# A change to a kernel

A Trainium2 kernel in raw Bass. Each change is traced through the code before it is run; then its result is given, and at the end why.

## The inputs

The reference program's inputs, by name, type and shape:

~~~text
x: float32 [32, 32, 256]
ctx_512: float32 [32, 257, 128]
L0_xattn_Wq: float32 [256, 256]
L0_xattn_bq: float32 [256]
L0_xattn_Wk: float32 [128, 256]
L0_xattn_bk: float32 [256]
L0_xattn_Wv: float32 [128, 256]
L0_xattn_bv: float32 [256]
L0_xattn_Wo: float32 [256, 256]
L0_xattn_bo: float32 [256]
L0_attn_gain: float32 []
L0_attn_w_q: float32 [256, 256]
L0_attn_w_k: float32 [256, 256]
L0_attn_w_v: float32 [256, 256]
L0_attn_w_o: float32 [256, 256]
L0_ffn_gate_w: float32 [8, 256]
L0_ffn_beta: float32 [8]
L0_ffn_gate_proj_w: float32 [8, 256, 512]
L0_ffn_up_proj_w: float32 [8, 256, 512]
L0_ffn_down_proj_w: float32 [8, 512, 256]
L0_ffn_shared_gate_w: float32 [1, 256, 512]
L0_ffn_shared_up_w: float32 [1, 256, 512]
L0_ffn_shared_down_w: float32 [1, 512, 256]
~~~

## The kernel

This version passes the check below. Parts that the changes do not touch are left out, as marked.

~~~python
import concourse.bass as bass
from concourse import mybir
from contextlib import ExitStack
F32 = mybir.dt.float32
F32R = mybir.dt.float32r
F16 = mybir.dt.float16
I32 = mybir.dt.int32
U32 = mybir.dt.uint32
ALU = mybir.AluOpType
ACT = mybir.ActivationFunctionType
AX = mybir.AxisListType
B, S, E = 32, 32, 256
LK, C = 257, 128
H, D = 16, 16
NE, M = 8, 512
P = 128
TOK = B * S
NT = TOK // P
SPT = P // S
G = 4
UW = 65
VP = 66
WW = 264
WD = WW + 16
TILES = (2 * TOK + NE * (P - 1)) // P
LN_EPS = 1e-5
MP_EPS = 1e-4
MP_MIX = 0.5 / (0.5 ** 2 + 0.5 ** 2) ** 0.5
ATT_SHIFT = -20.0
VW = S + 1
EARLY = 6
SPANS = ((0, 4), (4, 6), (6, 8))
FAR = 16384.0
RW = E + 8
NR = 4
NV = 6
W4T = 3
def perceiver_kernel(nc, a, out, xs_dram, u_dram):
    ctx = ExitStack()
    with ctx:
        def sb(name, shape, dt=F32, stack=ctx):
            return stack.enter_context(nc.sbuf_tensor(name, shape, dt))
        def sem(name):
            return ctx.enter_context(nc.semaphore(name))
        quad = ctx.enter_context(nc.psum_tensor("quad", [P, 4, 512], F32))
        bank = [quad[:, i, :] for i in range(4)] + [ctx.enter_context(nc.psum_tensor(f"bank{i}", [P, 512], F32)) for i in range(4, 8)]
        ident = sb("ident", [P, P])
        ident16 = sb("ident16", [P, P], F16)
        head_mask = sb("head_mask", [P, 8, 16])
        tri = sb("tri", [P, P])
        far_f = [sb(f"far_f{i}", [P, P]) for i in range(2)]
        far = [sb(f"far{i}", [P, P], F16) for i in range(2)]
        ones = sb("ones", [P, P])
        iota_i = sb("iota_i", [P, 32], I32)
        iota_f = sb("iota_f", [P, 32])
        eps_ln = sb("eps_ln", [P, 1])
        shift_c = sb("shift_c", [P, 1])
        x = sb("x", [P, NT, E])
        xrows = sb("xrows", [P, NT, RW])
        xn = xrows[:, :, 0:E]
        pad_row = sb("pad_row", [P, RW])
        xnT = sb("xnT", [P, 2, TOK])
        acc = sb("acc", [P, NT, E])
        ln_st = sb("ln_st", [P, NT, 6])
        ln_mv = sb("ln_mv", [P, NT, 2])
        ln_rs = sb("ln_rs", [P, NT])
        wq = sb("wq", [P, 2, E])
        wk = sb("wk", [P, E])
        wv = sb("wv", [P, E])
        wo = sb("wo", [P, 2, E])
        bqkv = sb("bqkv", [P, 3, 2])
        mask4 = sb("mask4", [P, 4])
        bo = sb("bo", [P, E])
        gain = sb("gain", [P, 1])
        gwT = sb("gwT", [P, 2, NE])
        beta = sb("beta", [P, NE])
        w4T = sb("w4T", [P, 2, 4, E])
        sa = ExitStack()
        vT = sb("vT", [P, 2, B, VW], F32, sa)
        sq = [sb(f"sq{i}", [P, 512], F32, sa) for i in range(2)]
        ss = sb("ss", [P, NT, 32], F32, sa)
        rn = sb("rn", [P, NT, 32], F32, sa)
        rw = sb("rw", [P, NT, H], F32, sa)
        rden = [sb(f"rden{i}", [P, 8], F32, sa) for i in range(2)]
        qk = sb("qk", [P, NT, 512], F32, sa)
        wraw = qk[:, 0:4, :].rearrange("p w (o n) -> p w o n", o=2)
# ... lines 87 to 105 left out
        bo_f = sb("bo_f", [P, E], F32, sa)
        wss = sb("wss", [P, 4, 2], F32, sa)
        wsc = sb("wsc", [P, 4, 2], F32, sa)
        sa.close()
        sc = ExitStack()
        wdn = sb("wdn", [P, NE, 4, E], F32, sc)
        xrow = [sb(f"xrow{i}", [P, RW], F32, sc) for i in range(NR)]
        ghit = [sb(f"ghit{i}", [P, 2], F32, sc) for i in range(2)]
        gsel = [sb(f"gsel{i}", [P, 1], F32, sc) for i in range(NR)]
        xT = [sb(f"xT{i}", [P, 2, P], F32, sc) for i in range(2)]
        sg = [sb(f"sg{i}", [P, M], F32, sc) for i in range(2)]
        hid = [sb(f"hid{i}", [P, M], F32, sc) for i in range(2)]
        hT = [sb(f"hT{i}", [P, 4, P], F32, sc) for i in range(2)]
        yrow = [sb(f"yrow{i}", [P, E], F32, sc) for i in range(2)]
        lg = sb("lg", [P, NT, NE], F32, sc)
        sel = sb("sel", [P, NT, NE], F32, sc)
        top = sb("top", [P, NT, 8], F32, sc)
        tidx = sb("tidx", [P, NT, 8], U32, sc)
        tix = sb("tix", [P, 2, NT], F32, sc)
# ... lines 125 to 128 left out
        before = sb("before", [P, NE, NT + 1], F32, sc)
# ... lines 130 to 133 left out
        ntile = sb("ntile", [P, NE], F32, sc)
        tend = sb("tend", [P, NE + 1], F32, sc)
        cmpj = sb("cmpj", [P, 24, NE], F32, sc)
        te_f = sb("te_f", [P, 24], F32, sc)
        te_i = sb("te_i", [P, 24], I32, sc)
        sl_f = sb("sl_f", [P, 2, NT], F32, sc)
        sl_i = sb("sl_i", [P, 2, NT], I32, sc)
        sb("spacer", [P, 640], F32, sc)
        wgu = sb("wgu", [P, NE, 2, 2, M], F32, sc)
        sgu = sb("sgu", [P, 2, 2, M], F32, sc)
        sdn = sb("sdn", [P, 4, E], F32, sc)
        sc.close()
        def s_(names):
            return [sem(n) for n in names.split()]
        ld_x, ld_w, ld_m, ld_b, ld_s, ld_e, ld_d, xs_pad = s_("ld_x ld_w ld_m ld_b ld_s ld_e ld_d xs_pad")
        ld_x0, ld_q, ld_k, ld_v, ld_g = s_("ld_x0 ld_q ld_k ld_v ld_g")
        ld_c = s_("ld_c0 ld_c1")
        pool_k, pool_c, dve_c, act_c = s_("pool_k pool_c dve_c act_c")
        ln_rows, vt_ones = s_("ln_rows vt_ones")
        n2_stat, n2_dev, n2_rows, N2_ps, n2_out = s_("n2_stat n2_dev n2_rows N2_ps n2_out")
        n3_stat, n3_dev, n3_rows, N3_ps, n3_out = s_("n3_stat n3_dev n3_rows N3_ps n3_out")
        res_bias = sem("res_bias")
# ... lines 156 to 165 left out
        VL_ps, vl_out, cat_ok, CC_ps, cc_out, WO_ps, x2_ok, x2_st, BO_ps, bo_ok = s_("VL_ps vl_out cat_ok CC_ps cc_out WO_ps x2_ok x2_st BO_ps bo_ok")
        eps_ok, w4_dev, den_ok = s_("eps_ok w4_dev den_ok")
        QK_ps, qk_out, sq_ok, ss_ok, rt_ok, VT_ps, vt_out = s_("QK_ps qk_out sq_ok ss_ok rt_ok VT_ps vt_out")
        qn_ok, SB_ps, exb, far_ok, OB_ps, o_out, W2_ps, x3_ok = s_("qn_ok SB_ps exb far_ok OB_ps o_out W2_ps x3_ok")
        LG_ps, both_ok, RK_ps, gl_ok, ge_ok, te_ok, slot_ok, scat = s_("LG_ps both_ok RK_ps gl_ok ge_ok te_ok slot_ok scat")
        row_in = s_("row_in0 row_in1 row_in2 row_in3")
        g_hit, g_sel, added, info_ok = s_("g_hit g_sel added info_ok")
        XT_ps, xt_out, G_ps, GU_ps, silu_ok, hid_ok, HT_ps, ht_out, Y_ps, y_out = s_("XT_ps xt_out G_ps GU_ps silu_ok hid_ok HT_ps ht_out Y_ps y_out")
        stored = sem("stored")
        N_BIAS = 3
        x_rows = a["x"].rearrange("b s e -> (b s) e").rearrange("(t p) e -> p t e", p=P)
        out_rows = out[0:TOK, :].rearrange("(t p) e -> p t e", p=P)
        def diag(t):
            return wide[t % 2][:, :].rearrange("p (h c) -> p h c", h=4)[:, :, 0:4 * UW].rearrange("p h (g c) -> p g h c", c=UW)[:, :, :, 0:D]
        def sums(t):
            rows = wide[t % 2][:, 0:4 * WW].rearrange("p (h c) -> p h c", h=4)
            return rows[:, :, 0:4 * UW].rearrange("p h (g c) -> p g h c", c=UW)[:, :, :, UW - 1], rows[:, :, 4 * UW:WW].rearrange("p h g -> p g h")
        def wait(eng, s, v):
            if not isinstance(v, int) or v > 0:
                eng.wait_ge(s, v)
        def heads(v):
            return v.rearrange("p (h d) -> p h d", d=D)
        def pair(p):
            return slice(2 * p * P, (2 * p + 2) * P)
        def qk_bank(t):
            return bank[(0, 1, 2, 0, 5, 6, 6, 7)[t]]
        def vt_bank(p):
            return bank[(3, 3, 7, 6)[p]]
        def w2_bank(t):
            return bank[7 if t == 0 else 6 + t % 2]
        with nc.Block() as block:
            @block.sync
            def _(sp):
                def context(g):
                    sp.dma_start(cT[g % 2][:, :, :], a["ctxT"][g]).then_inc(ld_c[g % 2], 16)
# ... lines 201 to 213 left out
                def turn(n):
                    wait(sp, U_ps, n - 2)
                    for h in range(2):
                        sp.wait_ge(p_los, 2 * n + h + 1)
                        sp.dma_start(pT[n % 3][:, h, :, :], p16[n % 2][:, h, :, :, :].rearrange("p a g k -> p (a g k)"),
                                     transpose=True).then_inc(turned[n % 3], 16)
                def attended(t):
                    for j in range(4):
                        sp.wait_ge(un_out[j], 16 * (t + 1))
                    wait(sp, cat_ok, t - 1)
                    sp.dma_start(wide[t % 2][:, 0:4 * WW], u_dram[t].rearrange("(r h) c -> r (h c)", h=4)).then_inc(wide_in[t % 2], 16)
                turn(0)
# ... lines 226 to 238 left out
                sp.wait_ge(WO_ps, NT)
                sp.dma_start(sgu[:, 0, :, :], a["L0_ffn_shared_gate_w"].rearrange("a (k p) m -> p (a k) m", p=P)).then_inc(ld_s, 16)
                sp.dma_start(sgu[:, 1, :, :], a["L0_ffn_shared_up_w"].rearrange("a (k p) m -> p (a k) m", p=P)).then_inc(ld_s, 16)
                sp.dma_start(sdn[:, :, :], a["L0_ffn_shared_down_w"].rearrange("a (k p) n -> p (a k) n", p=P)).then_inc(ld_s, 16)
                sp.wait_ge(pool_k, 3)
                sp.dma_start(xs_dram.rearrange("(j p) e -> p j e", p=P),
                             pad_row[:, :].rearrange("p (a e) -> p a e", a=1).to_broadcast([P, TILES, RW])).then_inc(xs_pad, 16)
                for e in range(NE):
                    sp.dma_start(wgu[:, e, 0, :, :], a["L0_ffn_gate_proj_w"][e].rearrange("(k p) m -> p k m", p=P)).then_inc(ld_e, 16)
                    sp.dma_start(wgu[:, e, 1, :, :], a["L0_ffn_up_proj_w"][e].rearrange("(k p) m -> p k m", p=P)).then_inc(ld_e, 16)
                sp.wait_ge(W2_ps, NT)
                for e in range(NE):
                    sp.dma_start(wdn[:, e, :, :], a["L0_ffn_down_proj_w"][e].rearrange("(k p) n -> p k n", p=P)).then_inc(ld_d, 16)
                def rows_in(n):
                    sp.dma_start(xrow[n % NR][:, :], xs_dram[n * P:(n + 1) * P, :]).then_inc(row_in[n % NR], 16)
                for t in range(NT):
                    sp.wait_ge(y_out, t + 1)
                    sp.dma_start(out_rows[:, t, :], acc[:, t, :]).then_inc(stored, 16)
                    if t == NT // 2:
# ... lines 258 to 268 left out
            def _(pool):
                links = [0]
                def link(ins):
                    links[0] += 1
                    ins.then_inc(pool_c, 1)
                    pool.wait_ge(pool_c, links[0])
# ... lines 275 to 281 left out
                link(pool.affine_select(out=head_mask[:, :, :], in_=head_mask[:, :, :], compare_op=ALU.is_ge, fill=0.0,
                                        base=15, pattern=[[16, 8], [0, 16]], channel_multiplier=-1))
                pool.tensor_tensor(out=mask4[:, :], in0=head_mask[:, 0:4, 0], in1=head_mask[:, 4:8, 0], op=ALU.add).then_inc(mask_ok, 1)
                for i in range(NV):
                    for v, one in ((v_hi, 1.0), (v_lo, 0.0)):
# ... lines 287 to 296 left out
                link(pool.memset(xrows[:, :, E:RW], 0.0))
                pool.iota(xrows[:, :, E:E + 1].bitcast(I32), pattern=[[P, NT], [0, 1]], base=0, channel_multiplier=1).then_inc(pool_k, 1)
                link(pool.memset(pad_row[:, :], 0.0))
                pool.iota(pad_row[:, E:E + 1].bitcast(I32), pattern=[[1, 1]], base=TOK, channel_multiplier=1).then_inc(pool_k, 1)
                def split(n, h):
                    h2 = slice(2 * h, 2 * h + 2)
                    pool.wait_ge(exps, 4 * n + 2 * h + 2)
                    if h == 0 and n >= 2:
                        pool.wait_ge(turned[(n - 2) % 3], 32 * ((n - 2) // 3 + 1))
                    pool.tensor_scalar(out=p16[n % 2][:, h, 0, :, :], in0=prob[n % 4][:, h2, 0:256], scalar1=1.0, scalar2=0.0,
                                       op0=ALU.mult, op1=ALU.add).then_inc(p_his, 1)
                    pool.wait_ge(p_his, 2 * n + h + 1)
                    pool.tensor_tensor(out=p16[n % 2][:, h, 1, :, :], in0=prob[n % 4][:, h2, 0:256], in1=p16[n % 2][:, h, 0, :, :],
                                       op=ALU.subtract).then_inc(p_los, 1)
                def bias(t):
                    pool.wait_ge(ln_rows, t + 1)
                    pool.tensor_tensor(out=x[:, t, :], in0=x[:, t, :], in1=bo_f[:, :], op=ALU.add).then_inc(res_bias, 1)
                def far_factor(i, step):
                    head = far_f[i][:, :].rearrange("p (n k) -> p n k", n=8)
# ... lines 316 to 325 left out
                for n in range(B):
                    t, j = divmod(n, 4)
                    split(n, 0)
                    split(n, 1)
                    wait(pool, un_out[j], 16 * t)
                    pool.tensor_copy(un[j][:, 4 * UW:WW], prob[n % 4][:, :, 256:257].rearrange("p g a -> p (g a)")).then_inc(p_last, 1)
                    if n == 3:
                        pool.wait_ge(ld_g, 32)
                        pool.tensor_copy(clb[:, :, :], clT[:, :].rearrange("p (b a) -> p b a", a=1).to_broadcast([P, B, S])).then_inc(cl_ok, 1)
                    if n in (8, 9):
                        pool.wait_ge(w4_rt, 1)
                        for w in (2 * n - 16, 2 * n - 15):
                            for o in range(2):
                                pool.tensor_scalar(out=wraw[:, w, o, :], in0=wraw[:, w, o, :], scalar1=wsc[:, w, o:o + 1], scalar2=1.0,
                                                   op0=ALU.mult, op1=ALU.mult).then_inc(w4_n, 1)
                    if 6 <= n < 26:
                        far_factor((n - 6) // 10, (n - 6) % 10)
# ... lines 343 to 348 left out
                pool.wait_ge(slot_ok, 1)
                pool.wait_ge(xs_pad, 16)
                pool.wait_ge(info_ok, 1)
                for t in range(NT):
                    for r in range(2):
                        pool.indirect_dma_start(xs_dram, bass.IndirectOffsetOnAxis(ap=sl_i[:, r, t:t + 1], axis=0),
                                                xrows[:, t, :], None).then_inc(scat, 16)
                pool.wait_ge(stored, 16 * NT)
                for n in range(TILES):
                    pool.wait_ge(y_out, NT + n + 1)
                    wait(pool, added, 16 * n)
                    pool.indirect_dma_start(out, bass.IndirectOffsetOnAxis(ap=xrow[n % NR][:, E:E + 1].bitcast(I32), axis=0),
                                            yrow[n % 2][:, :], None, compute_op=ALU.add).then_inc(added, 16)
            @block.scalar
            def _(act):
                def copy(o, i):
                    return act.activation(o, i, ACT.Copy)
                def deviation(done, signal, i, span):
                    tiles = slice(*span)
                    act.wait_ge(done, i + 1)
                    act.activation(ln_rs[:, tiles], ln_mv[:, tiles, 1], ACT.Sqrt, bias=eps_ln[:, 0:1]).then_inc(signal, 1)
                def n2_out_(p):
                    act.wait_ge(N2_ps, p + 1)
                    copy(xnT[:, :, pair(p)], bank[6][:, :].rearrange("p (k n) -> p k n", k=2)).then_inc(n2_out, 1)
                def n3_out_(p):
                    act.wait_ge(N3_ps, p + 1)
                    copy(xnT[:, :, pair(p)], bank[2 + p % 2][:, :].rearrange("p (k n) -> p k n", k=2)).then_inc(n3_out, 1)
                def qk_out_(t):
                    act.wait_ge(QK_ps, t + 1)
                    wait(act, ss_ok, t - 1)
                    act.activation(sq[t % 2][:, :], qk_bank(t)[:, :], ACT.Square).then_inc(sq_ok, 1)
                    copy(qk[:, t, :], qk_bank(t)[:, :]).then_inc(qk_out, 1)
                def vt_out_(p):
                    act.wait_ge(VT_ps, p + 1)
                    copy(vT[:, :, 8 * p:8 * p + 8, 0:S], vt_bank(p)[:, :].rearrange("p (h b s) -> p h b s", h=2, b=8)).then_inc(vt_out, 1)
                def root(g):
                    act.wait_ge(ss_ok, 4 * g + 4)
                    act.activation(rn[:, 4 * g:4 * g + 4, :], ss[:, 4 * g:4 * g + 4, :], ACT.Sqrt).then_inc(rt_ok, 1)
                def weights_(t):
                    act.wait_ge(SB_ps, t + 1)
                    if t == 0:
                        act.wait_ge(p_los, 2 * B)
                        act.wait_ge(p_last, B)
                    elif t >= 4:
                        act.wait_ge(OB_ps, t - 3)
                    act.activation(prob[t % 4][:, :, 0:256], quad[:, :, 0:256], ACT.Exp, bias=shift_c[:, 0:1]).then_inc(exb, 1)
                def first_norm(i, tiles):
                    act.wait_ge(ln1_stat, i + 1)
                    act.activation(ln_rs[:, tiles], ln_mv[:, tiles, 1], ACT.Sqrt, bias=eps_ln[:, 0:1]).then_inc(ln1_dev, 1)
                def k_out(m, f):
                    act.wait_ge((K0_ps, K1_ps)[f], m + 1)
                    wait(act, S_ps, 2 * (m - 3) + f + 1)
                    act.activation(kT[m % 3][:, f, :], bank[6 + f][:, 0:LK], ACT.Identity, bias=bqkv[:, 1, f:f + 1]).then_inc((k0_out, k1_out)[f], 1)
                def v_hi_(m):
                    act.wait_ge(V_ps, m + 1)
                    wait(act, U_ps, m - NV + 1)
                    copy(v_hi[m % NV][:, :, :, 0:64].rearrange("p t g d -> p (t g) d"), bank[5][:, :].rearrange("p (n d) -> p n d", d=64)).then_inc(v_his, 1)
                def lnt_out_(t):
                    act.wait_ge(LNT_ps, t + 1)
                    copy(xnT[:, :, t * P:(t + 1) * P], bank[4][:, 0:2 * P].rearrange("p (k n) -> p k n", k=2)).then_inc(lnt_out, 1)
                def cc_out_(t):
                    act.wait_ge(CC_ps, t + 1)
                    copy(ccT[t % 2][:, :, :], bank[4][:, 0:2 * P].rearrange("p (k n) -> p k n", k=2)).then_inc(cc_out, 1)
                def exp_(m, h):
                    act.wait_ge(mx, 2 * m + h + 1)
                    if h == 0:
                        wait(act, p_los, 2 * (m - 3))
                        wait(act, p_last, m - 3)
                    for g in (2 * h, 2 * h + 1):
                        act.activation(prob[m % 4][:, g, :], quad[:, g, 0:LK], ACT.Exp, bias=negmax[m % 4][:, g:g + 1]).then_inc(exps, 1)
                def u_out_(n):
                    act.wait_ge(U_ps, n + 1)
                    wait(act, un_out[n % 4], 16 * (n // 4))
                    copy(un[n % 4][:, 0:4 * UW], bank[7][:, 0:4 * UW]).then_inc(u_out, 1)
                act.wait_ge(eps_ok, 1)
                first_norm(0, slice(0, 1))
# ... lines 425 to 446 left out
                for n in range(B - 3):
# ... lines 448 to 471 left out
                    if t in (W4T, W4T + 1) and j < 2:
                        i = 2 * (t - W4T) + j
                        act.wait_ge(w4_ps, i + 1)
                        copy(w4T[:, i % 2, 2 * (i // 2):2 * (i // 2) + 2, :], bank[4][:, :].rearrange("p (w o) -> p w o", w=2)).then_inc(w4_ok, 1)
                    u_out_(n)
                    if n == B - 5:
# ... lines 478 to 514 left out
                n3_out_(3)
                def silu(q):
                    s = q % 2
                    act.wait_ge(G_ps, q + 1)
                    wait(act, hid_ok, q - 1)
                    act.activation(sg[s][:, :], bank[2 * s][:, :], ACT.Silu).then_inc(silu_ok, 1)
                def hidden(q):
                    act.wait_ge(HT_ps, q + 1)
                    wait(act, Y_ps, q - 1)
                    copy(hT[q % 2][:, :, :], bank[5][:, :].rearrange("p (k n) -> p k n", k=4)).then_inc(ht_out, 1)
                silu(0)
                for q in range(NT - 1):
                    silu(q + 1)
                    hidden(q)
                    if q == 0:
                        act.wait_ge(gl_ok, 1)
                        act.activation(gate[:, :, :], gate[:, :, :], ACT.Exp, scale=-1.0).then_inc(ge_ok, 1)
                hidden(NT - 1)
                silu(NT)
                for q in range(NT, NT + TILES):
                    if q + 1 < NT + TILES:
                        silu(q + 1)
                    hidden(q)
            @block.vector
            def _(dve):
                links = [0]
                def link(ins):
                    links[0] += 1
                    ins.then_inc(dve_c, 1)
                    dve.wait_ge(dve_c, links[0])
                def tt(o, i0, i1, op):
                    return dve.tensor_tensor(out=o, in0=i0, in1=i1, op=op)
                def first_stats(tiles):
                    for t in tiles:
                        last = dve.bn_stats(ln_st[:, t, :], x[:, t, :])
                    link(last)
                    for t in tiles:
                        last = dve.bn_aggr(ln_mv[:, t, :], ln_st[:, t, :])
                    last.then_inc(ln1_stat, 1)
                def first_norm(i, span):
                    dve.wait_ge(ln1_dev, i + 1)
                    link(dve.reciprocal(ln_rs[:, span], ln_rs[:, span]))
                def masked_q(t):
                    dve.wait_ge(Q_ps, t + 1)
                    wait(dve, S_ps, 8 * (t - 1))
                    for f in range(2):
                        dve.scalar_tensor_tensor(out=qm[t % 2][:, f, :, :, :].rearrange("p b q h -> p (b q) h"),
                                                 in0=bank[4][:, f * P:(f + 1) * P].rearrange("p (q a) -> p q a", a=1).to_broadcast([P, P, 4]),
                                                 scalar=bqkv[:, 0, f:f + 1],
                                                 in1=mask4[:, :].rearrange("p (a h) -> p a h", a=1).to_broadcast([P, P, 4]),
                                                 op0=ALU.add, op1=ALU.mult).then_inc(qm_ok, 1)
                def v_lo_(m):
                    dve.wait_ge(v_his, m + 1)
                    tt(v_lo[m % NV][:, :, :, 0:64].rearrange("p t g d -> p (t g) d"), bank[5][:, :].rearrange("p (n d) -> p n d", d=64),
                       v_hi[m % NV][:, :, :, 0:64].rearrange("p t g d -> p (t g) d"), ALU.subtract).then_inc(v_los, 1)
                def max_(m, h):
                    dve.wait_ge(S_ps, 2 * m + h + 1)
                    dve.tensor_reduce(negmax[m % 4][:, 2 * h:2 * h + 2], quad[:, 2 * h:2 * h + 2, 0:LK], axis=AX.X, op=ALU.max,
                                      negate=True).then_inc(mx, 1)
                def sums_(t):
                    dve.wait_ge(wide_in[t % 2], 16 * (t // 2 + 1))
                    total, plast = sums(t)
                    link(tt(den[t % 2][:, :, :], total, plast, ALU.add))
                    dve.reciprocal(den[t % 2][:, :, :], den[t % 2][:, :, :]).then_inc(den_ok, 1)
                def last_key(t):
                    dve.wait_ge(VL_ps, t + 1)
                    tt(cat[t % 2][:, :].rearrange("p (g h d) -> p g h d", g=G, h=4), bank[4][:, 0:E].rearrange("p (g h d) -> p g h d", g=G, h=4),
                       sums(t)[1].rearrange("p g (h a) -> p g h a", a=1).to_broadcast([P, G, 4, D]), ALU.mult).then_inc(vl_out, 1)
                def cat_(t):
                    c4 = cat[t % 2][:, :].rearrange("p (g h d) -> p g h d", g=G, h=4)
                    dve.wait_ge(vl_out, t + 1)
                    dve.wait_ge(den_ok, t + 1)
                    link(tt(c4, c4, diag(t), ALU.add))
                    tt(c4, c4, den[t % 2][:, :, :].rearrange("p g (h a) -> p g h a", a=1).to_broadcast([P, G, 4, D]), ALU.mult).then_inc(cat_ok, 1)
                def x2_(t):
                    dve.wait_ge(WO_ps, t + 1)
                    dve.wait_ge(res_bias, t + 1)
                    tt(x[:, t, :], x[:, t, :], bank[4][:, 0:E], ALU.add).then_inc(x2_ok, 1)
                def x2_stats(t):
                    dve.wait_ge(x2_ok, t + 1)
                    dve.bn_stats(ln_st[:, t, :], x[:, t, :]).then_inc(x2_st, 1)
                def first_rows(t):
                    dve.tensor_scalar(out=xn[:, t, :], in0=x[:, t, :], scalar1=ln_mv[:, t, 0:1], scalar2=ln_rs[:, t:t + 1],
                                      op0=ALU.subtract, op1=ALU.mult).then_inc(ln_rows, 1)
                def gather(span, signal):
                    for t in range(*span):
                        last = dve.bn_aggr(ln_mv[:, t, :], ln_st[:, t, :])
                    last.then_inc(signal, 1)
                def invert(i, signal, span):
                    tiles = slice(*span)
                    dve.wait_ge(signal, i + 1)
                    link(dve.reciprocal(ln_rs[:, tiles], ln_rs[:, tiles]))
                def norm_rows(t, signal):
                    dve.tensor_scalar(out=xn[:, t, :], in0=x[:, t, :], scalar1=ln_mv[:, t, 0:1], scalar2=ln_rs[:, t:t + 1],
                                      op0=ALU.subtract, op1=ALU.mult).then_inc(signal, 1)
                def ss_(t):
                    dve.wait_ge(sq_ok, t + 1)
                    dve.tensor_reduce(ss[:, t, :], sq[t % 2][:, :].rearrange("p (h d) -> p h d", d=D), axis=AX.X, op=ALU.add).then_inc(ss_ok, 1)
                def scales(g):
                    r = rn[:, 4 * g:4 * g + 4, :]
                    dve.wait_ge(rt_ok, g + 1)
                    link(dve.tensor_scalar(out=r, in0=r, scalar1=D ** -0.5, scalar2=MP_EPS, op0=ALU.mult, op1=ALU.add))
                    link(dve.reciprocal(r, r))
                    link(dve.scalar_tensor_tensor(out=rw[:, 4 * g:4 * g + 4, :], in0=r[:, :, 0:H], scalar=S ** -0.5, in1=r[:, :, H:2 * H],
                                                  op0=ALU.mult, op1=ALU.mult))
                def qn_(t):
                    dve.wait_ge(qk_out, t + 1)
                    tt(heads(qk[:, t, 0:E]), heads(qk[:, t, 0:E]), rw[:, t, :].rearrange("p (h a) -> p h a", a=1).to_broadcast([P, H, D]),
                       ALU.mult).then_inc(qn_ok, 1)
                def o_(t):
                    dve.wait_ge(OB_ps, t + 1)
                    blk = bank[5 - t % 2][:, 0:8 * VW].rearrange("p (n v) -> p n v", n=8)
                    link(dve.reciprocal(rden[t % 2][:, :], blk[:, :, S]))
                    tt(oT[:, :, t * P:(t + 1) * P].rearrange("p h (b s) -> p h b s", b=4), blk[:, :, 0:S].rearrange("p (h b) s -> p h b s", h=2),
                       rden[t % 2][:, :].rearrange("p (h b a) -> p h b a", h=2, a=1).to_broadcast([P, 2, 4, S]), ALU.mult).then_inc(o_out, 1)
                def x3_(t):
                    dve.wait_ge(W2_ps, t + 1)
                    link(tt(xn[:, t, :], xn[:, t, :], w2_bank(t)[:, 0:E], ALU.add))
                    dve.scalar_tensor_tensor(out=x[:, t, :], in0=xn[:, t, :], scalar=MP_MIX, in1=x[:, t, :], op0=ALU.mult,
                                             op1=ALU.add).then_inc(x3_ok, 1)
                def x3_stats(t):
                    dve.wait_ge(x3_ok, t + 1)
                    last = dve.bn_stats(ln_st[:, t, :], x[:, t, :])
                    if t in (3, 5, 7):
                        link(last)
# ... lines 640 to 793 left out
                link(last)
                tt(both[:, :, :], oh[:, 0, :, :], oh[:, 1, :, :], ALU.add).then_inc(both_ok, 1)
                for r in range(2):
                    last = tt(tmp[:, r, :, :], oh[:, r, :, :], lg[:, :, :], ALU.mult)
                link(last)
                dve.tensor_reduce(gate[:, :, :], tmp[:, :, :, :], axis=AX.X, op=ALU.add).then_inc(gl_ok, 1)
                def up(q):
                    s = q % 2
                    dve.wait_ge(silu_ok, q + 1)
                    dve.wait_ge(GU_ps, q + 1)
                    wait(dve, HT_ps, q - 1)
                    tt(hid[s][:, :], sg[s][:, :], bank[2 * s + 1][:, :], ALU.mult).then_inc(hid_ok, 1)
                link(dve.memset(cz[:, :, 0:1], 0.0))
                link(dve.memset(cm[:, :, :], 1.0))
# ... lines 808 to 831 left out
                dve.tensor_copy(xrows[:, :, E + 1:E + 3], tidx[:, :, 0:2])
                dve.reciprocal(xrows[:, :, E + 3:E + 5].rearrange("p t r -> p r t"), gate[:, :, :]).then_inc(info_ok, 1)
                link(tt(cmpj[:, :, :], iota_f[:, 0:24].rearrange("p (j a) -> p j a", a=1).to_broadcast([P, 24, NE]),
                        tend[:, 1:NE + 1].rearrange("p (a e) -> p a e", a=1).to_broadcast([P, 24, NE]), ALU.is_ge))
                link(dve.tensor_reduce(te_f[:, :], cmpj[:, :, :], axis=AX.X, op=ALU.add))
                dve.tensor_scalar(out=te_i[:, :], in0=te_f[:, :], scalar1=float(NE - 1), scalar2=None, op0=ALU.min).then_inc(te_ok, 1)
                def xt_(k):
                    dve.wait_ge(XT_ps, k + 1)
                    row = xrow[k % NR]
                    dve.scalar_tensor_tensor(out=ghit[k % 2][:, :], in0=row[:, E + 1:E + 3], scalar=te_f[:, k:k + 1], in1=row[:, E + 3:E + 5],
                                             op0=ALU.is_equal, op1=ALU.mult).then_inc(g_hit, 1)
                    dve.tensor_copy(xT[k % 2][:, :, :], bank[4][:, 0:256].rearrange("p (k n) -> p k n", k=2)).then_inc(xt_out, 1)
                    dve.wait_ge(g_hit, k + 1)
                    dve.tensor_reduce(gsel[k % NR][:, :], ghit[k % 2][:, :], axis=AX.X, op=ALU.add).then_inc(g_sel, 1)
                def y_(q):
                    s = q % 2
                    dve.wait_ge(Y_ps, q + 1)
                    if q < NT:
                        tt(acc[:, q, :], x[:, q, :], bank[6 + s][:, 0:E], ALU.add).then_inc(y_out, 1)
                    else:
                        k = q - NT
                        wait(dve, added, 16 * (k - 1))
                        dve.wait_ge(g_sel, k + 1)
                        dve.tensor_scalar(out=yrow[s][:, :], in0=bank[6 + s][:, 0:E], scalar1=gsel[k % NR][:, 0:1], scalar2=None,
                                          op0=ALU.mult).then_inc(y_out, 1)
                y_(0)
                for q in range(1, NT - 1):
                    up(q + 1)
                    y_(q)
                y_(NT - 1)
                xt_(0)
                xt_(1)
                up(NT)
                for k in range(TILES):
                    if k + 2 < TILES:
                        xt_(k + 2)
                    if k + 1 < TILES:
                        up(NT + k + 1)
                    y_(NT + k)
            @block.tensor
            def _(pe):
                def mm(o, l, r, first=True, last=True):
                    return pe.matmul(o, l, r, start=first, stop=last)
                def k_(m, f):
                    if f == 0:
                        if m % 4 == 0:
                            pe.wait_ge(ld_c[m // 4 % 2], 16 * (m // 8 + 1))
                        wait(pe, k0_out, m)
                    elif m < 5:
                        wait(pe, k1_out, m)
                    else:
                        pe.wait_ge(u_out, m - 4)
                    mm(bank[6 + f][:, 0:LK], wk[:, f * P:(f + 1) * P], cT[m // 4 % 2][:, m % 4, :]).then_inc((K0_ps, K1_ps)[f], 1)
                def v_(m):
                    wait(pe, v_los, m)
                    for kt in range(2):
                        last = mm(bank[5][:, kt * E:(kt + 1) * E], cT[m // 4 % 2][:, m % 4, kt * P:(kt + 1) * P], wv[:, :])
                    last.then_inc(V_ps, 1)
                def s_(m, h):
                    t, j = divmod(m, 4)
                    pe.wait_ge((k0_out, k1_out)[h], m + 1)
                    if j == 0:
                        pe.wait_ge(qm_ok, 2 * t + h + 1)
                    if m > 0:
                        pe.wait_ge(exps, 4 * (m - 1) + 2 * h + 2)
                    for r in range(2):
                        rows = slice(64 * r, 64 * r + 64)
                        last = mm(quad[:, 2 * h + r, 0:LK], qm[t % 2][rows, h, j, :, :].rearrange("p q h -> p (q h)"), kT[m % 3][rows, h, :])
                    last.then_inc(S_ps, 1)
                def u_(n):
                    pe.wait_ge(turned[n % 3], 32 * (n // 3 + 1))
                    pe.wait_ge(v_los, n + 1)
                    pe.wait_ge(k1_out, min(n + 5, B))
                    wait(pe, u_out, n)
                    for g in range(G):
                        h, r = divmod(g, 2)
# ... lines 908 to 913 left out
                def lnt_(t):
                    pe.wait_ge(ln_rows, t + 1)
                    for f in range(2):
                        last = pe.transpose(bank[4][:, f * P:(f + 1) * P], xn[:, t, f * P:(f + 1) * P], ident[:, :])
                    last.then_inc(LNT_ps, 1)
                def q_(t):
                    pe.wait_ge(lnt_out, t + 1)
                    for f in range(2):
                        for k in range(2):
                            last = mm(bank[4][:, f * P:(f + 1) * P], wq[:, k, f * P:(f + 1) * P], xnT[:, k, t * P:(t + 1) * P], k == 0, k == 1)
                    last.then_inc(Q_ps, 1)
                def w4_(i):
                    half, k = divmod(i, 2)
                    pe.wait_ge(w4_n, 8)
                    for w in range(2):
                        for o in range(2):
                            last = pe.transpose(bank[4][:, w * E + o * P:w * E + (o + 1) * P], wraw[:, 2 * half + w, o, k * P:(k + 1) * P], ident[:, :])
                    last.then_inc(w4_ps, 1)
                def vl_(t):
                    pe.wait_ge(cl_ok, 1)
                    mm(bank[4][:, 0:E], clb[:, 4 * t:4 * t + 4, :].rearrange("f b s -> f (b s)"), wv[:, :]).then_inc(VL_ps, 1)
                def cc_(t):
                    pe.wait_ge(cat_ok, t + 1)
                    for f in range(2):
                        last = pe.transpose(bank[4][:, f * P:(f + 1) * P], cat[t % 2][:, f * P:(f + 1) * P], ident[:, :])
                    last.then_inc(CC_ps, 1)
                def wo_(t):
                    pe.wait_ge(cc_out, t + 1)
                    for k in range(2):
                        last = mm(bank[4][:, 0:E], ccT[t % 2][:, k, :], wo[:, k, :], k == 0, k == 1)
                    last.then_inc(WO_ps, 1)
# ... lines 945 to 986 left out
                def transposed(dst, p):
                    for k in range(2):
                        for i in range(2):
                            last = pe.transpose(dst[:, (2 * k + i) * P:(2 * k + i + 1) * P], xn[:, 2 * p + i, k * P:(k + 1) * P], ident[:, :])
                    return last
                def n2_(p):
                    pe.wait_ge(n2_rows, 2 * p + 2)
                    if p == 0:
                        pe.wait_ge(k0_out, B)
                    else:
                        pe.wait_ge(n2_out, p)
                    transposed(bank[6], p).then_inc(N2_ps, 1)
# ... lines 999 to 1066 left out
                def n3_(p):
                    pe.wait_ge(n3_rows, 2 * p + 2)
                    if p == 0:
                        pe.wait_ge(exb, NT)
                    elif p > 1:
                        pe.wait_ge(n3_out, p - 1)
                    transposed(bank[2 + p % 2], p).then_inc(N3_ps, 1)
                def lg_(t):
                    pe.wait_ge(n3_out, t // 2 + 1)
                    if t == 0:
                        pe.wait_ge(ld_g, 32)
                        pe.wait_ge(o_out, NT)
                    for k in range(2):
                        last = mm(bank[4][:, t * NE:(t + 1) * NE], xnT[:, k, t * P:(t + 1) * P], gwT[:, k, :], k == 0, k == 1)
                    if t == NT - 1:
                        last.then_inc(LG_ps, 1)
                te = {}
                def expert(k):
                    te[k] = pe.value_load(te_i[0:1, k:k + 1], min_val=0, max_val=NE - 1)
                def up_half(q, n):
                    s = q % 2
                    if n == 0:
                        wait(pe, silu_ok, q - 1)
                        if q >= NT:
                            pe.wait_ge(xt_out, q - NT + 1)
                    else:
                        wait(pe, hid_ok, q - 1)
                    for k in range(2):
                        if q < NT:
                            l, r = xnT[:, k, q * P:(q + 1) * P], sgu[:, n, k, :]
                        else:
                            l = xT[s][:, k, :]
                            r = wgu[:, bass.ds(te[q - NT], 1), n, k, :].rearrange("p a m -> p (a m)")
                        last = mm(bank[2 * s + n][:, :], l, r, k == 0, k == 1)
                    last.then_inc(G_ps if n == 0 else GU_ps, 1)
                def hidden(q):
                    pe.wait_ge(hid_ok, q + 1)
                    wait(pe, ht_out, q)
                    for k in range(4):
                        last = pe.transpose(bank[5][:, k * P:(k + 1) * P], hid[q % 2][:, k * P:(k + 1) * P], ident[:, :])
                    last.then_inc(HT_ps, 1)
                def down(q):
                    s = q % 2
                    pe.wait_ge(ht_out, q + 1)
                    wait(pe, y_out, q - 1)
                    for k in range(4):
                        if q < NT:
                            r = sdn[:, k, :]
                        else:
                            r = wdn[:, bass.ds(te[q - NT], 1), k, :].rearrange("p a m -> p (a m)")
                        last = mm(bank[6 + s][:, 0:E], hT[s][:, k, :], r, k == 0, k == 3)
                    last.then_inc(Y_ps, 1)
                def rows(k):
                    pe.wait_ge(row_in[k % NR], (k // NR + 1) * 16)
                    wait(pe, xt_out, k)
                    for f in range(2):
                        last = pe.transpose(bank[4][:, f * P:(f + 1) * P], xrow[k % NR][:, f * P:(f + 1) * P], ident[:, :])
                    last.then_inc(XT_ps, 1)
# ... lines 1125 to 1228 left out
                lg_(6)
                lg_(7)
                up_half(0, 1)
                pe.wait_ge(both_ok, 1)
                mm(bank[4][:, 64:128], ones[:, :], both[:, :, :].rearrange("p t e -> p (t e)"))
                mm(bank[4][:, 128:192], tri[:, :], both[:, :, :].rearrange("p t e -> p (t e)")).then_inc(RK_ps, 1)
                for q in range(NT - 1):
                    up_half(q + 1, 0)
                    hidden(q)
                    up_half(q + 1, 1)
                    down(q)
                hidden(NT - 1)
                down(NT - 1)
                pe.wait_ge(te_ok, 1)
                expert(0)
                rows(0)
                rows(1)
                pe.wait_ge(ld_e, 16 * 2 * NE)
                up_half(NT, 0)
                expert(1)
                up_half(NT, 1)
                pe.wait_ge(ld_d, 16 * NE)
                for k in range(TILES):
                    q = NT + k
                    if k + 1 < TILES:
                        up_half(q + 1, 0)
                    if k + 2 < TILES:
                        expert(k + 2)
                    hidden(q)
                    if k + 2 < TILES:
                        rows(k + 2)
                    if k + 1 < TILES:
                        up_half(q + 1, 1)
                    down(q)
_INS = ['x', 'L0_xattn_Wq', 'L0_xattn_Wk', 'L0_xattn_Wv', 'L0_xattn_Wo', 'L0_xattn_bo', 'L0_attn_gain', 'L0_attn_w_q', 'L0_attn_w_k', 'L0_attn_w_v', 'L0_attn_w_o',
        'L0_ffn_beta', 'L0_ffn_gate_proj_w', 'L0_ffn_up_proj_w', 'L0_ffn_down_proj_w',
        'L0_ffn_shared_gate_w', 'L0_ffn_shared_up_w', 'L0_ffn_shared_down_w']
def kernel(**inputs):
    import numpy as _np
    import concourse.bacc as _bacc
    from concourse import mybir as _mybir
    from concourse.bass_utils import run_bass_kernel_spmd as _run
    nc = _bacc.Bacc("TRN2", target_bir_lowering=False, num_devices=1)
# ... lines 1272 to 1278 left out
    for name, v in given.items():
# ... lines 1280 to 1283 left out
        aps[name] = nc.dram_tensor(f"in_{name}", v.shape, _mybir.dt.from_np(v.dtype), kind="ExternalInput").ap()
    out = nc.dram_tensor("out_0", (TOK + P, E), F32, kind="ExternalOutput").ap()
    xs = nc.dram_tensor("routed_rows", [TILES * P, RW], F32).ap()
    attended = nc.dram_tensor("attended", [NT, 4 * P, WW], F32).ap()
# ... lines 1288 to 1291 left out
~~~

## The check

Each version is built for the chip and then run in the instruction-level simulator with its race detector on. The run must end, and the outputs must be finite and agree with the reference within bounds. A version can fail by a data race, a semaphore race, a deadlock, NaN or inf, wrong values, a read of memory that it has not written, or a refusal by the build. The simulator fills memory that was never written with NaN and refuses most reads of bytes that still belong to an earlier tile. The race detector takes semaphore waits and drains, with what follows from them, as order. Queue order serves between TensorE's matmuls and transposes, except in the row-tile case below; on another engine it does not order a compute instruction's write after an earlier compute instruction's read, whatever the distance. It also counts as data races, when nothing orders them, two engines on one PSUM bank and 32-partition quadrant, reads included; two matmuls from different row tiles of one tiling mode into one bank and quadrant; and two Pool instructions in which different Q7 cores both read or both write the same 16 partitions, the cores being counted from each operand's start partition. A wait on an engine's compute instruction covers its earlier compute instructions. Most reads of SBUF or PSUM bytes last written under another tensor's name are refused, padding included.

## Change 1, to the kernel above

~~~diff
--- before.py
+++ after.py
@@ -55,11 +55,7 @@
         iota_f = sb("iota_f", [P, 32])
         eps_ln = sb("eps_ln", [P, 1])
         shift_c = sb("shift_c", [P, 1])
-        x = sb("x", [P, NT, E])
-        xrows = sb("xrows", [P, NT, RW])
-        xn = xrows[:, :, 0:E]
         pad_row = sb("pad_row", [P, RW])
-        xnT = sb("xnT", [P, 2, TOK])
         acc = sb("acc", [P, NT, E])
         ln_st = sb("ln_st", [P, NT, 6])
         ln_mv = sb("ln_mv", [P, NT, 2])
@@ -74,7 +70,12 @@
         gain = sb("gain", [P, 1])
         gwT = sb("gwT", [P, 2, NE])
         beta = sb("beta", [P, NE])
-        w4T = sb("w4T", [P, 2, 4, E])
+        st = ExitStack()
+        w4T = sb("w4T", [P, 2, 4, E], F32, st)
+        xnT = sb("xnT", [P, 2, TOK], F32, st)
+        x = sb("x", [P, NT, E], F32, st)
+        xrows = sb("xrows", [P, NT, RW], F32, st)
+        xn = xrows[:, :, 0:E]
         sa = ExitStack()
         vT = sb("vT", [P, 2, B, VW], F32, sa)
         sq = [sb(f"sq{i}", [P, 512], F32, sa) for i in range(2)]
@@ -112,7 +113,8 @@
         xrow = [sb(f"xrow{i}", [P, RW], F32, sc) for i in range(NR)]
         ghit = [sb(f"ghit{i}", [P, 2], F32, sc) for i in range(2)]
         gsel = [sb(f"gsel{i}", [P, 1], F32, sc) for i in range(NR)]
-        xT = [sb(f"xT{i}", [P, 2, P], F32, sc) for i in range(2)]
+        xh = [sb(f"xh{i}", [P, 2, P], F32R, sc) for i in range(2)]
+        xl = [sb(f"xl{i}", [P, 2, P], F32R, sc) for i in range(2)]
         sg = [sb(f"sg{i}", [P, M], F32, sc) for i in range(2)]
         hid = [sb(f"hid{i}", [P, M], F32, sc) for i in range(2)]
         hT = [sb(f"hT{i}", [P, 4, P], F32, sc) for i in range(2)]
@@ -140,9 +142,18 @@
         sl_i = sb("sl_i", [P, 2, NT], I32, sc)
         sb("spacer", [P, 640], F32, sc)
         wgu = sb("wgu", [P, NE, 2, 2, M], F32, sc)
-        sgu = sb("sgu", [P, 2, 2, M], F32, sc)
         sdn = sb("sdn", [P, 4, E], F32, sc)
+        sg_only = ExitStack()
+        sgu = sb("sgu", [P, 2, 2, M], F32, sg_only)
+        sg_only.close()
+        wl1 = sb("wl1", [P, 2, 2, M], F32R, sc)
         sc.close()
+        st.close()
+        sr = ExitStack()
+        wh = [sb(f"wh{i}", [P, 2, 2, M], F32R, sr) for i in range(2)]
+        sb("spacer2", [P, NT, E], F32, sr)
+        wl = [sb("wl0", [P, 2, 2, M], F32R, sr), wl1]
+        sr.close()
         def s_(names):
             return [sem(n) for n in names.split()]
         ld_x, ld_w, ld_m, ld_b, ld_s, ld_e, ld_d, xs_pad = s_("ld_x ld_w ld_m ld_b ld_s ld_e ld_d xs_pad")
@@ -172,6 +183,7 @@
         g_hit, g_sel, added, info_ok = s_("g_hit g_sel added info_ok")
         XT_ps, xt_out, G_ps, GU_ps, silu_ok, hid_ok, HT_ps, ht_out, Y_ps, y_out = s_("XT_ps xt_out G_ps GU_ps silu_ok hid_ok HT_ps ht_out Y_ps y_out")
         stored = sem("stored")
+        wh_g, wh_u, wl_g, wl_u, xh_ok = s_("wh_g wh_u wl_g wl_u xh_ok")
         N_BIAS = 3
         x_rows = a["x"].rearrange("b s e -> (b s) e").rearrange("(t p) e -> p t e", p=P)
         out_rows = out[0:TOK, :].rearrange("(t p) e -> p t e", p=P)
@@ -522,19 +534,39 @@
                     act.wait_ge(HT_ps, q + 1)
                     wait(act, Y_ps, q - 1)
                     copy(hT[q % 2][:, :, :], bank[5][:, :].rearrange("p (k n) -> p k n", k=4)).then_inc(ht_out, 1)
+                def high(k):
+                    e = act.value_load(te_i[0:1, k:k + 1], min_val=0, max_val=NE - 1)
+                    if k > 0:
+                        act.wait_ge(GU_ps, NT + k - 1)
+                    for n in range(2):
+                        copy(wh[k % 2][:, n, :, :], wgu[:, bass.ds(e, 1), n, :, :].rearrange("p a k m -> p (a k) m")).then_inc((wh_g, wh_u)[n], 1)
+                def y_(q):
+                    s = q % 2
+                    k = q - NT
+                    act.wait_ge(Y_ps, q + 1)
+                    wait(act, added, 16 * (k - 1))
+                    act.wait_ge(g_sel, k + 1)
+                    act.activation(yrow[s][:, :], bank[6 + s][:, 0:E], ACT.Copy, scale=gsel[k % NR][:, 0:1]).then_inc(y_out, 1)
                 silu(0)
                 for q in range(NT - 1):
                     silu(q + 1)
                     hidden(q)
+                    if q == NT - 3:
+                        act.wait_ge(te_ok, 1)
+                        act.wait_ge(ld_e, 16 * 2 * NE)
+                        high(0)
                     if q == 0:
                         act.wait_ge(gl_ok, 1)
                         act.activation(gate[:, :, :], gate[:, :, :], ACT.Exp, scale=-1.0).then_inc(ge_ok, 1)
-                hidden(NT - 1)
-                silu(NT)
-                for q in range(NT, NT + TILES):
+                for q in range(NT - 1, NT + TILES):
+                    if q + 2 < NT + TILES:
+                        high(q + 2 - NT)
+                    if q > NT:
+                        y_(q - 1)
                     if q + 1 < NT + TILES:
                         silu(q + 1)
                     hidden(q)
+                y_(NT + TILES - 1)
             @block.vector
             def _(dve):
                 links = [0]
@@ -840,34 +872,41 @@
                     row = xrow[k % NR]
                     dve.scalar_tensor_tensor(out=ghit[k % 2][:, :], in0=row[:, E + 1:E + 3], scalar=te_f[:, k:k + 1], in1=row[:, E + 3:E + 5],
                                              op0=ALU.is_equal, op1=ALU.mult).then_inc(g_hit, 1)
-                    dve.tensor_copy(xT[k % 2][:, :, :], bank[4][:, 0:256].rearrange("p (k n) -> p k n", k=2)).then_inc(xt_out, 1)
+                    wait(dve, GU_ps, NT + k - 1 if k >= 2 else 0)
+                    dve.tensor_copy(xh[k % 2][:, :, :], bank[4][:, 0:256].rearrange("p (k n) -> p k n", k=2)).then_inc(xh_ok, 1)
+                    dve.wait_ge(xh_ok, k + 1)
+                    tt(xl[k % 2][:, :, :], bank[4][:, 0:256].rearrange("p (k n) -> p k n", k=2), xh[k % 2][:, :, :].bitcast(F32),
+                       ALU.subtract).then_inc(xt_out, 1)
                     dve.wait_ge(g_hit, k + 1)
                     dve.tensor_reduce(gsel[k % NR][:, :], ghit[k % 2][:, :], axis=AX.X, op=ALU.add).then_inc(g_sel, 1)
                 def y_(q):
                     s = q % 2
                     dve.wait_ge(Y_ps, q + 1)
-                    if q < NT:
-                        tt(acc[:, q, :], x[:, q, :], bank[6 + s][:, 0:E], ALU.add).then_inc(y_out, 1)
-                    else:
-                        k = q - NT
-                        wait(dve, added, 16 * (k - 1))
-                        dve.wait_ge(g_sel, k + 1)
-                        dve.tensor_scalar(out=yrow[s][:, :], in0=bank[6 + s][:, 0:E], scalar1=gsel[k % NR][:, 0:1], scalar2=None,
-                                          op0=ALU.mult).then_inc(y_out, 1)
+                    tt(acc[:, q, :], x[:, q, :], bank[6 + s][:, 0:E], ALU.add).then_inc(y_out, 1)
+                def low(k):
+                    e = dve.value_load(te_i[0:1, k:k + 1], min_val=0, max_val=NE - 1)
+                    for n in range(2):
+                        dve.wait_ge((wh_g, wh_u)[n], k + 1)
+                        tt(wl[k % 2][:, n, :, :], wgu[:, bass.ds(e, 1), n, :, :].rearrange("p a k m -> p (a k) m"), wh[k % 2][:, n, :, :].bitcast(F32),
+                           ALU.subtract).then_inc((wl_g, wl_u)[n], 1)
                 y_(0)
                 for q in range(1, NT - 1):
                     up(q + 1)
+                    if q == NT - 2:
+                        xt_(0)
                     y_(q)
-                y_(NT - 1)
-                xt_(0)
-                xt_(1)
-                up(NT)
-                for k in range(TILES):
+                    if q == NT - 3:
+                        dve.wait_ge(te_ok, 1)
+                        dve.wait_ge(scat, 16 * 2 * NT)
+                        low(0)
+                for k in range(-1, TILES):
                     if k + 2 < TILES:
+                        low(k + 2)
                         xt_(k + 2)
                     if k + 1 < TILES:
                         up(NT + k + 1)
-                    y_(NT + k)
+                    if k < 0:
+                        y_(NT - 1)
             @block.tensor
             def _(pe):
                 def mm(o, l, r, first=True, last=True):
@@ -1087,17 +1126,20 @@
                     s = q % 2
                     if n == 0:
                         wait(pe, silu_ok, q - 1)
-                        if q >= NT:
-                            pe.wait_ge(xt_out, q - NT + 1)
                     else:
                         wait(pe, hid_ok, q - 1)
-                    for k in range(2):
-                        if q < NT:
-                            l, r = xnT[:, k, q * P:(q + 1) * P], sgu[:, n, k, :]
-                        else:
-                            l = xT[s][:, k, :]
-                            r = wgu[:, bass.ds(te[q - NT], 1), n, k, :].rearrange("p a m -> p (a m)")
-                        last = mm(bank[2 * s + n][:, :], l, r, k == 0, k == 1)
+                    o = bank[2 * s + n][:, :]
+                    if q < NT:
+                        for k in range(2):
+                            last = mm(o, xnT[:, k, q * P:(q + 1) * P], sgu[:, n, k, :], k == 0, k == 1)
+                    else:
+                        if n == 0:
+                            pe.wait_ge(xt_out, q - NT + 1)
+                        pe.wait_ge((wl_g, wl_u)[n], q - NT + 1)
+                        for k in range(2):
+                            mm(o, xh[s][:, k, :], wh[s][:, n, k, :], k == 0, False)
+                            mm(o, xh[s][:, k, :], wl[s][:, n, k, :], False, False)
+                            last = mm(o, xl[s][:, k, :], wh[s][:, n, k, :], False, k == 1)
                     last.then_inc(G_ps if n == 0 else GU_ps, 1)
                 def hidden(q):
                     pe.wait_ge(hid_ok, q + 1)
@@ -1235,30 +1277,23 @@
                 for q in range(NT - 1):
                     up_half(q + 1, 0)
                     hidden(q)
+                    if q == NT - 2:
+                        rows(0)
                     up_half(q + 1, 1)
                     down(q)
-                hidden(NT - 1)
-                down(NT - 1)
                 pe.wait_ge(te_ok, 1)
-                expert(0)
-                rows(0)
-                rows(1)
-                pe.wait_ge(ld_e, 16 * 2 * NE)
-                up_half(NT, 0)
-                expert(1)
-                up_half(NT, 1)
-                pe.wait_ge(ld_d, 16 * NE)
-                for k in range(TILES):
+                for k in range(-1, TILES):
                     q = NT + k
                     if k + 1 < TILES:
                         up_half(q + 1, 0)
-                    if k + 2 < TILES:
-                        expert(k + 2)
+                        expert(k + 1)
                     hidden(q)
                     if k + 2 < TILES:
                         rows(k + 2)
                     if k + 1 < TILES:
                         up_half(q + 1, 1)
+                    if k == 0:
+                        pe.wait_ge(ld_d, 16 * NE)
                     down(q)
 _INS = ['x', 'L0_xattn_Wq', 'L0_xattn_Wk', 'L0_xattn_Wv', 'L0_xattn_Wo', 'L0_xattn_bo', 'L0_attn_gain', 'L0_attn_w_q', 'L0_attn_w_k', 'L0_attn_w_v', 'L0_attn_w_o',
         'L0_ffn_beta', 'L0_ffn_gate_proj_w', 'L0_ffn_up_proj_w', 'L0_ffn_down_proj_w',
~~~

### Trace

1. The diff, hunk by hunk.
   - `x`, `xrows`, `xnT` and `w4T` move to stack `st`, in the order w4T, xnT, x, xrows.
   - `xT` becomes `xh` and `xl` (F32R, two each), which is 2048 B more in `sc`.
   - `sgu` moves behind `sdn`, with `wl1` at the same place. After `st.close()`, stack `sr` holds `wh0`, `wh1`, `spacer2` and `wl0`.
   - New semaphores are `wh_g wh_u wl_g wl_u xh_ok`.
   - ACT gains `high(k)` and `y_(q)` for q>=NT, with a new tail loop.
   - DVE's `xt_` splits into high and low parts, `y_` keeps q<NT only, `low(k)` is new, and the loop is reordered.
   - PE's `up_half` makes three F32R products per k. `rows(0)` moves to q=6, and the tail starts at k=-1.

2. Overlay in `st`/`sr`. w4T, xnT and x are 8192 B each and xrows is 8448 B. wh0 (8192) falls on w4T, wh1 on xnT, spacer2 on x, and wl0 on the first 8192 B of xrows. The closing order sc, then st, is nested.
   - Could x be overwritten while `y_(7)` reads it? Only the unwritten spacer2 lies there.
   - xrows: its last readers are the scatters, and `dve.wait_ge(scat, 16 * 2 * NT)` = 256 precedes `low(0)`. Closed.
   - xnT: `high(1)` waits `GU_ps` >= 8, so up_half(7,1) is done and with it every shared read.
   - w4T: its reader `w2_` is left out. The n3, lg and up chain before te_ok comes after W2 through x3, so those reads are behind it.

3. wl1 lies on sgu. `low(1)` waits `wh_g` >= 2, signalled by `high(1)` after GU_ps 8, so sgu is dead. Reuse: `high(2)` waits GU_ps 9, which is up_half(8,1), the last reader of wh0 and wl0. `low(2)` waits `wh_g` 3 and inherits that. `high(3)` waits GU_ps 10. That product waited `wl_u` 2, so `low(1)` has read wh1. Closed.

4. Other `sc` shifts. wgu and the small buffers move up 2048 B, and sgu ends 2048 B higher. The `sa` names beneath are in left-out lines, so that overlap cannot be formed. The sgu, sdn and wgu loads keep their waits, `WO_ps` NT and `pool_k` 3. The growth is small.

5. Operands. `tt(xl, bank[4], xh.bitcast(F32))` has one PSUM input, which the Trainium skill's PSUM page permits. Both matmul operands are F32R and were written as F32R by ACT or DVE before use. The Trainium skill does not say how F32R is rounded; the three products hh, hl and lh keep the residues of both operands. The flags run start at k=0's first product and stop at k=1's last, one group per bank. ACT's `scale=gsel[...]` is a [P,1] pointer operand, which the ScalarE page lists. `te_i` is loaded on ACT and DVE after `te_ok` waits.

6. Is bank 4 safe for the early `rows(0)`? It used to follow `te_ok`. At q=6, `hidden(6)` precedes it and waits `hid_ok` 7. `up(6)` is issued on DVE after the rank arithmetic and te_ok, so the bank-4 reads are covered. `row_in[0]` also needs the scatters. Closed by `pe.wait_ge(hid_ok, q + 1)`.

7. Deadlock, first trips.
   - ACT q=5: silu(6), hidden(5), then high(0) on te_ok and ld_e. DVE: up(6), y_(5), low(0) on scat and wh_g 1. Neither needs the other's later work.
   - PE q=6: rows(0) needs SP's row loads; lines 258-268 are partly hidden, but their trigger t=4 needs y_out 5, given by y_(4). Then up_half(7,1) lets DVE pass up(7) and xt_(0), and lets ACT pass high(1).
   - PE k=-1: up_half(8,0) needs xt_out 1 and wl_g 1, both given. hidden(7) needs up(7). rows(1) needs xt_out 1. up_half(8,1) needs hid_ok 7.
   - DVE k=-1: low(1) on wh_g 2, xt_(1), up(8) on GU_ps 9, y_(7) on Y_ps 8.
   - Middle trip k=10: PE's up_half(19,0) needs xt_out 12 and wl_g 12, issued by DVE at its k=9. Last trip: ACT's q=30 does y_(29) and hidden(30), then y_(30).
   No cycle shows.

8. `y_out` now has two writers: DVE for q=0..7 (values 1..8) and ACT from q=8. The waits are SP `sp.wait_ge(y_out, t + 1)` for 1..8, Pool `NT + n + 1` and PE `wait(pe, y_out, q - 1)`. Question: is ACT's first increment, y_(8), ordered after DVE's eighth, y_(7)?
   - ACT's y_(8) waits `Y_ps` 9, nothing on `added` (value -16), and `g_sel` 1.
   - Y_ps 9 is down(8). Its waits are ht_out 9, y_out **7**, and ld_d. Value 7 covers y_(0) to y_(6), not y_(7).
   - PE before down(8): hidden(8) waits hid_ok 9, which is up(8), issued on DVE just *before* y_(7). rows(2) waits xt_out 2, which is xt_(1), also before. up_half(9,0) and (9,1) wait xt_out 2, wl_g/wl_u 2 (low(1)), silu_ok 8 and hid_ok 8, all before y_(7).
   - ACT before y_(8): silu(9) waits hid_ok 8, hidden(8) waits HT_ps 9, and high(3) waits GU_ps 10, which is up_half(9,1). None reaches past up(8).
   - DVE's first signals after y_(7) are wl_g 3 (low(2)), xt_out 3 and hid_ok 10. PE needs wl_g 3 only in up_half(10,0), behind down(8).
   So nothing orders the two increments.

9. Consequence: SP's wait for `y_out` 8 at t=7 can be met by seven DVE increments plus ACT's y_(8). It then stores `acc[:, 7, :]` while y_(7) may still be writing it. Formerly both increments came from one engine in queue order. Execution timing will probably put y_(7) first, but the detector judges by waits, and no wait separates them.

10. Other uses of the same count. PE's down(9) waits y_out 8 to reuse bank 7, but up_half(10,0) precedes it and needs low(2), which follows y_(7), so that bank is ordered. Pool's wait of 9 needs all nine increments. From q=9 on, the increments are ACT's alone.

11. `xh` reuse: xt_(2) waits GU_ps 9, which is up_half(8,1), the last reader of xh0 and xl0. The self-read of xh is closed by `dve.wait_ge(xh_ok, k + 1)`. `yrow` on ACT waits `added` 16*(k-1), as the DVE version did.

12. Weighing: the overlays, operands and progress hold as far as printed. The y_out fault does not depend on the schedule, since the missing order is in the code: two engines increment one semaphore without order around a wait of 8. The possible race on `acc[:, 7, :]` is a consequence of that ambiguous wait. The forecast is a semaphore race on `y_out`.

Verdict before the run: it fails with a semaphore race (chance of passing: 8 in 100).

### Result

The version failed with a semaphore race.

~~~text
SemaphoreRace: Activation (I-2086) increments semaphore 225:y_out from 8 to 9 and is not ordered after SP (I-429)'s wait for it >= 8, which can be met by DVE (I-3535) (incremented it to 8) and also by this update: on hardware the wait may pass after either.
~~~

## Trying a fix

Step 8 found this: Activation I-2086, y_(8) on ACT, takes `y_out` from 8 to 9, unordered after DVE I-3535, y_(7), and SP I-429's wait for 8. ACT's first increment must follow DVE's eighth; one wait in y_ supplies that.

~~~diff
--- before.py
+++ after.py
@@ -545,4 +545,6 @@
                     k = q - NT
                     act.wait_ge(Y_ps, q + 1)
+                    if q == NT:
+                        act.wait_ge(y_out, NT)
                     wait(act, added, 16 * (k - 1))
                     act.wait_ge(g_sel, k + 1)
~~~

ACT now increments only after all eight DVE increments, so waits up to 8 count DVE alone and later ones follow in ACT's order. DVE's y_(7) needs down(7), which precedes down(8) on PE and needs nothing from ACT's y_(8), so no cycle arises. The remaining risk is a hidden second fault: `gsel` reuse now crosses engines and likely rests on SP's left-out wait on `added`, and the overlays under `sc` are partly unprinted. Chance of passing: 80 in 100.

The patched version passed the check.

The pass confirms that the wait at `q == NT` cures the fault and that the order closes no cycle; the patched version was not run on a chip. ACT's `y_(8)` can no longer overlap DVE's `y_(7)`. ACT's steps after `y_(8)` gain no new order from the wait: `silu(10)`, the first of them, already needed `low(2)`, issued after `y_(7)`. The forecast's word on `gsel` reuse guessed at SP's left-out wait, but printed lines already give that order: `xt_(k + 4)` needs `rows(k + 4)`, which PE issues after its `hidden(NT + k + 2)`. That step waits for ACT's `hidden(NT + k + 1)`, which ACT issues after `y_(NT + k)`.

## Why change 1 failed

The rule is the check's: an increment that a wait did not count, but by which the wait can also be met, must be ordered after that wait or after the increments it counted. Before the change DVE made every increment of `y_out`, so one engine's order kept them apart.

On a chip the harm is possible: engines synchronise only through semaphores, by the Trainium skill's architecture overview, so SP could store `acc[:, 7, :]` before DVE has written it. Likely timing would hide it; not run.

The trace in hindsight. The forecast was right, and step 8 decided it by finding that `down(8)` asks `y_out` for 7, not 8. Step 7's "DVE at its k=9" holds: the DVE loop issues `low(k + 2)` and `xt_(k + 2)`, so `wl_g` 12 and `xt_out` 12, which are `low(11)` and `xt_(11)`, come at k=9. Step 4 is false in "sgu ends 2048 B higher": `sgu` also moves behind the 4096 B of `sdn`, so it ends 6144 B higher than before, and it is the end of stack `sc` that rises by 2048 B. The forecast does not rest on that number. Steps 2, 4 and 7 leaned partly on left-out lines (`w2_`, the `sa` names, the row loads). The failed run does not settle those doubts; the patched version, which keeps that layout and loop order, settles them for the simulator.

To carry over. When part of a producer's work moves to another engine but keeps its semaphore, check for each wait on that count whether the new engine's first increment is ordered after it or after the increments that it counts; otherwise make the new engine wait for the old one's last increment, or give it its own semaphore and change the waits to match.
